# A change to a kernel

A Trainium2 kernel in raw Bass. Each change is traced through the code before it is run; then its result is given, and at the end why.

## The inputs

From the reference program:

~~~python
kernel_name = 'mk_adaln_attn_ffn_d1_seqx_r8_ba4d8b'
~~~

The reference program's inputs, by name, type and shape:

~~~text
x: float32 [8, 128, 512]
itok_B_0_23: int32 [8]
itok_B_4_50: int32 [8]
L0_cond_W: float32 [512, 512]
L0_cond_b: float32 [512]
L0_cond_lora_As: float32 [32, 512, 16]
L0_cond_lora_Bs: float32 [32, 16, 512]
L0_attn_scales_q: float32 [4, 4096]
L0_attn_scales_k: float32 [4, 1024]
L0_attn_scales_v: float32 [4, 1024]
L0_attn_scales_o: float32 [32, 512]
L0_attn_qw_q: int32 [512, 4096]
L0_attn_qw_k: int32 [512, 1024]
L0_attn_qw_v: int32 [512, 1024]
L0_attn_qw_o: int32 [4096, 512]
L0_cond2_A: float32 [64, 512, 16]
L0_cond2_B: float32 [64, 16, 512]
L0_ffn_gamma: float32 [512]
L0_ffn_beta: float32 [512]
L0_ffn_w1: float32 [512, 512]
L0_ffn_b1: float32 [512]
L0_ffn_w3: float32 [512, 512]
L0_ffn_b3: float32 [512]
~~~

## The kernel

This version passes the check below. Parts that the changes do not touch are left out, as marked.

~~~python
import concourse.bass as bass
from concourse import mybir
from contextlib import ExitStack
import numpy as np
F32 = mybir.dt.float32
F32R = mybir.dt.float32r
BF16 = mybir.dt.bfloat16
F16 = mybir.dt.float16
I32 = mybir.dt.int32
ALU = mybir.AluOpType
ACT = mybir.ActivationFunctionType
AX = mybir.AxisListType
P = 128
B = 8
D = 512
T = B * P
C = D // P
NH, NKV = 32, 8
REP = NH // NKV
R = 16
HALF = T // 2
HB = B // 2
# ... lines 23 to 35 left out
K_ID, K_COS, K_SIN, K_TRI, K_ONE, K_BLK = 0, P, 2 * P, 3 * P, 4 * P, 5 * P
# ... lines 37 to 50 left out
def build(nc, x, ids_a, ids_b, W, bias, lora_a, lora_b, sc_q, sc_k, sc_v, sc_o, qw_q, qw_k, qw_v, qw_o,
# ... lines 52 to 54 left out
    with ctx:
        ctx.enter_context(nc.allow_non_contiguous_dma(reason="a bias of 512 values, one per partition"))
        def sb(name, shape, dt=F32):
            return ctx.enter_context(nc.sbuf_tensor(name, shape, dt))
        def sem(name):
            return ctx.enter_context(nc.semaphore(name))
        consts = sb("consts", [P, K_END])
        ident, ones = consts[:, K_ID:K_ID + P], consts[:, K_ONE:K_ONE + P]
# ... lines 63 to 71 left out
        accT = sb("accT", [P, C, T])
        h_hi = sb("h_hi", [P, C, T], F16)
        h_lo = sb("h_lo", [P, C, T], F16)
        h_scaled = sb("h_scaled", [P, C, HALF])
# ... lines 76 to 96 left out
        so_cols = sb("so_cols", [P, NH, C])
        so_now = sb("so_now", [P, 2, C])
        part_out = sb("part_out", [P, T])
        sc_cols = sb("sc_cols", [P, NH + 2 * NKV, C])
# ... lines 101 to 115 left out
        ff_scale = sb("ff_scale", [P, 2, C])
        ff_inv = sb("ff_inv", [P, 2, C])
        ff_row = sb("ff_row", [P, 2, D])
# ... lines 119 to 122 left out
        low_bT = sb("low_bT", [P, C, P])
# ... lines 124 to 127 left out
        b3_col = sb("b3_col", [P, C])
# ... lines 129 to 132 left out
        lA = qT[:, 0, 0:C * P].rearrange("p (c n) -> p c n", c=C)
        lB = qT[:, 0, C * P:C * P + D]
        nA = qT[:, 1, 0:C * P].rearrange("p (c n) -> p c n", c=C)
        nB = qT[:, 1, C * P:C * P + D]
# ... lines 137 to 142 stand in the diff
        low_h = kT[:, 0:2 * P]
        q_flat = qT[:, :, :].rearrange("p a (b i) -> p (a b) i", i=D)
        y_ln = eight
        resid = [q_flat[:, b, :] for b in range(4)] + [WT[:, b, :] for b in range(4)]
# ... lines 147 to 157 left out
        pair = [ctx.enter_context(nc.psum_tensor(f"pair{n}", [P, 2, HALF], F32)) for n in range(3)]
        flow = [ctx.enter_context(nc.psum_tensor(f"flow{n}", [P, HALF], F32)) for n in range(2)]
        banks = [pair[n // 2][:, n % 2, :] for n in range(6)] + [flow[0][:, :], flow[1][:, :]]
# ... lines 161 to 165 left out
        d_sc, d_rows = sem("d_sc"), sem("d_rows")
# ... lines 167 to 173 left out
        scT_done, scT_kept = sem("scT_done"), sem("scT_kept")
# ... lines 175 to 183 left out
        diag_made, ffrow_done, ffrow_kept = sem("diag_made"), sem("ffrow_done"), sem("ffrow_kept")
# ... lines 185 to 188 left out
        step_done, act_drained, dve_drained = sem("step_done"), sem("act_drained"), sem("dve_drained")
# ... lines 190 to 196 left out
        exp_done, inv_done = sem("exp_done"), sem("inv_done")
        probs_done = [sem("probs0_done"), sem("probs1_done")]
        probsT_done, probsT_kept = sem("probsT_done"), sem("probsT_kept")
        pv_done, ctx_kept, ctx_split = sem("pv_done"), sem("ctx_kept"), sem("ctx_split")
# ... lines 201 to 206 stand in the diff
        squares_done = sem("squares_done")
        var_done, std_done, ln_done = sem("var_done"), sem("std_done"), sem("ln_done")
        scaled_done, b3_added = sem("scaled_done"), sem("b3_added")
        resT_done, res_kept = sem("resT_done"), sem("res_kept")
# ... lines 211 to 219 left out
        Q, K, V, O, VALUES = "q", "k", "v", "o", "values"
        PERIOD = [[(Q, 0), (O, 1), (Q, 1), (Q, 2), (Q, 3), (K, 0), (O, 2), (O, 3), (K, 1), (O, 0)],
                  [(Q, 0), (O, 1), (Q, 1), (Q, 2), (Q, 3), (K, 2), (O, 2), (O, 3), (K, 3), (O, 0)],
                  [(Q, 0), (O, 1), (Q, 1), (Q, 2), (Q, 3), (V, 0), (O, 2), (V, 1), (O, 3), (V, 2), (O, 0)],
                  [(Q, 0), (O, 1), (Q, 1), (Q, 2), (V, 3), (Q, 3), (O, 2), (VALUES, 0), (O, 3), (O, 0)]]
        STEPS = [(h, s) for h in range(REP) for s in PERIOD[h]]
        SKIPPED = 3
        ADDED_BY_DMA = (O, 3)
        def present(h, s, first, last):
            if first and h == 0 and s[0] == O and s[1] > 0:
                return False
            return not (last and (s[0] in (K, V, VALUES) or s[0] == Q and h >= 2))
        def added_by_dma(h, s, last):
            return s == ADDED_BY_DMA and h % REP < REP - 1 and not (last and h >= 2)
        def by_act(h, s, last):
            return s[0] != O and s[1] == 0 or added_by_dma(h, s, last)
        def dma_adds(g, h):
            return (REP - 1) * g + h
# ... lines 238 to 251 left out
        def drains_by(g, h, s, first, last):
            act = by_act(h, s, last and h >= 0)
            skipped = sum(by_act(0, (O, c), False) == act for c in range(1, C))
            group = ACT_GROUP if act else DVE_GROUP
            if h < 0:
                later = [t for t in PERIOD[h][PERIOD[h].index(s) + 1:] if by_act(h, t, False) == act]
                return group * g - (skipped + len(later))
            mine = [t for t in STEPS if present(*t, first, last) and by_act(*t, last) == act]
            done = mine.index((h, s)) + 1
            if first:
                return done
            return group * g + (done - skipped)
# ... lines 264 to 271 left out
        STEPS_LOOP = steps_by(NKV - 1, REP - 1, (O, 0), False, True)
        DRAINS_LOOP = drains_by(NKV - 1, REP - 1, (O, 0), False, True)
        Q_PAIRS = [pair[2], pair[1], pair[0], pair[2]]
        V_PAIRS = [pair[1], pair[0], pair[2], pair[1]]
        TAIL_PAIR = {1: 0, 2: 2, 3: 1}
        STRIP = 2 * R
        STRIPS = [slice(STRIP * q, STRIP * q + STRIP) for q in range(HB)]
# ... lines 279 to 281 left out
        LOW_ORDER = [2 * q + j for j in range(2) for q in range(HB)]
        def two_seqs(q):
            return slice(2 * q * P, (2 * q + 2) * P)
        SCALED = [banks[0], banks[2], banks[4], banks[6], banks[0], banks[2], banks[0], banks[2]]
        RESID = [banks[3], banks[7]] + [banks[4]] * (B - 2)
# ... lines 287 to 296 left out
        ROW_BANKS = [banks[7], banks[1]]
# ... lines 298 to 324 left out
        def flat(ap):
            return ap.rearrange("p f n -> p (f n)")
        def scale_slot(kind, n=0):
            return {K: 2, V: 3}.get(kind, n % 2)
        def seq(b):
            return slice(b * P, (b + 1) * P)
# ... lines 331 to 336 left out
        def _(sp):
# ... lines 338 to 395 left out
            def body(g, first, last, loads=True):
                for h in range(REP):
# ... lines 398 to 402 left out
                    if present(h, (Q, 3), first, last):
                        sp.wait_ge(dve_drained, drains_by(g, h, (Q, 3), first, last))
                        wait(sp, q_sin, 2 * n + 2)
                        swap(swap_q, raw_q, swapped_q)
                    if h == 1 and not last:
                        sp.wait_ge(dve_drained, drains_by(g, h, (K, 3), first, last))
# ... lines 409 to 430 left out
        def _(pool):
# ... lines 432 to 435 left out
            for j, s in enumerate((sc_k, sc_v)):
                pool.dma_start(sc_nat[0:C * NKV, (1 + j) * P:(2 + j) * P],
                             s.rearrange("g (h n) -> (g h) n", n=P)).then_inc(d_sc, 16)
            pool.dma_start(so_nat, sc_o).then_inc(d_sc, 16)
            pool.dma_start(bias_col[:, :], bias.rearrange("(c p) -> p c", p=P)).then_inc(d_bias, 16)
# ... lines 441 to 443 left out
            pool.tensor_copy(ident_h[:, :], ident).then_inc(half_made, 1)
            pool.wait_ge(scales_in_unit, 1)
            copy_scale(2, NH, early_scales)
            copy_scale(3, NH + NKV, early_scales)
            pool.tensor_copy(sc_now[:, 0:2, :], sc_cols[:, 0:2, :]).then_inc(early_scales, 1)
            def early_part(table, source, into, f, done):
                pool.tensor_tensor(per_seq(into[:, f, :]), per_seq(source), on_each_seq(table), ALU.mult).then_inc(done, 1)
            def early_add(count, f, target, parts, done):
                pool.wait_ge(early_cos, count)
                pool.wait_ge(early_sin, count)
                pool.tensor_tensor(target[:, half[f]], parts[0][:, f, :], parts[1][:, f, :], ALU.add).then_inc(done, 1)
# ... lines 455 to 460 left out
            early_part(cos, early_home(Q, 0), rope_c, 0, early_cos)
# ... lines 462 to 468 left out
            early_part(cos, early_home(Q, 1), rope_c, 1, early_cos)
# ... lines 470 to 475 left out
            copy_scale(0, 2, q_scale_set)
            def round_weights(k):
                pool.wait_ge(ff_top, k // 2 + 1)
                pool.tensor_scalar(w_nat[k], w_nat[k], ff_inv[:, k // C, k % C:k % C + 1], HALF_MAGIC, ALU.mult, ALU.add).then_inc(ff_rounded, 1)
# ... lines 480 to 486 stand in the diff
                for h in range(REP):
                    n = REP * g + h
                    ahead = not (last and h == 3)
                    def q_part(table, source, into, ready, done, f):
                        pool.wait_ge(*ready)
                        wait(pool, q_roped, 2 * n + f + 1)
                        pool.tensor_tensor(per_seq(into[:, f, :]), per_seq(source[:, f, :]), on_each_seq(table), ALU.mult).then_inc(done, 1)
                    def q_cosine(f):
                        ready = (early_added, 15) if first and h == 0 else (dve_drained, drains_by(g, h - 1, (Q, 3), first, last))
# ... lines 496 to 498 left out
                    def q_add(f):
                        pool.wait_ge(q_cos, 2 * n + f + 1)
                        pool.wait_ge(q_sin, 2 * n + f + 1)
                        pool.tensor_tensor(qT[:, (h + 1) % 2, half[f]], rope_c[:, f, :], rope_s[:, f, :], ALU.add).then_inc(q_roped, 1)
                    def k_cosine(f):
                        pool.wait_ge(swapped_k, 32 * g + 32)
                        pool.tensor_tensor(per_seq(raw_k[:, f, :]), per_seq(raw_k[:, f, :]), on_each_seq(cos), ALU.mult).then_inc(k_cos, 1)
                    def k_sine(f):
                        pool.wait_ge(swapped_k, 32 * g + 32)
                        pool.tensor_tensor(per_seq(swap_k[:, f, :]), per_seq(swap_k[:, f, :]), on_each_seq(sin), ALU.mult).then_inc(k_sin, 1)
                    def k_add(f):
# ... lines 510 to 512 left out
                        pool.tensor_tensor(kT[:, half[f]], raw_k[:, f, :], swap_k[:, f, :], ALU.add).then_inc(k_roped, 1)
                    def add_part(late):
                        _, c = ADDED_BY_DMA
                        if not added_by_dma(late, (O, c), last and late >= 0) or first and late <= 0:
                            return
                        pool.dma_start(accT[:, c, :], part_out[:, :], accum_op=ALU.add).then_inc(d_added, 16)
                    def normalise(f):
                        pool.wait_ge(inv_done, 2 * n + f + 1)
                        pr = per_seq(probs[:, 0, f, :])
                        pool.tensor_tensor(pr, pr, rowinv[:, f, :].unsqueeze(2).broadcast_to([P, HB, P]), ALU.mult).then_inc(probs_done[f], 1)
                    if h == 0 and not last:
                        copy_scale(2, NH + 1 + g, k_scale_set)
# ... lines 525 to 533 left out
                    if not (first and h == 0):
                        if not (first and h == 1):
                            pool.wait_ge(dve_drained, drains_by(g, h - 1, (O, 2), first, last))
                            if added_by_dma(h - 1, (O, 3), last and h >= 1):
                                pool.wait_ge(act_drained, drains_by(g, h - 1, (O, 3), first, last))
                                wait(pool, d_added, 16 * (dma_adds(g, h - 1) - 1))
                            if h == 1 or not added_by_dma(h - 1, (O, 3), last and h >= 1):
                                pool.wait_ge(dve_drained, drains_by(g, h - 1 if h != 1 else -1, (O, 3), first, last))
                        pool.tensor_copy(so_now[:, h % 2:h % 2 + 1, :], so_cols[:, bass.ds(n, 1), :]).then_inc(so_set, 1)
# ... lines 543 to 560 left out
                    if h == 0 and not last:
                        copy_scale(3, NH + NKV + 1 + g, v_scale_set)
# ... lines 563 to 568 left out
            for k in range(2 * C):
                spread_scale(k)
            pool.wait_ge(d_rows, 64)
            pool.wait_ge(low_centred, 1)
# ... lines 573 to 581 stand in the diff
            def add_residual(b):
                pool.wait_ge(ff_scaled[1], b + 1)
                pool.wait_ge(res_kept, b + 1)
                pool.tensor_tensor(y_out[b], probs[:, 0, b % 2, :], resid[b], ALU.add).then_inc(out_made, 1)
# ... lines 586 to 598 left out
        def _(act):
# ... lines 600 to 604 left out
            act.activation(std[:, 0:1], ident[:, 0:1], ACT.Exp).then_inc(table_set, 1)
            def keep_x(b, bank):
                act.wait_ge(xT_done, b + 1)
                act.activation(accT[:, :, seq(b)], bank.rearrange("p (c n) -> p c n", c=C), ACT.Copy).then_inc(xT_act, 1)
            def keep_W(c):
                act.wait_ge(WT_done, c + 1)
                act.activation(WT[:, :, seq(c)], banks[4 + c].rearrange("p (c n) -> p c n", c=C), ACT.Copy).then_inc(WT_act, 1)
# ... lines 612 to 615 left out
            def keep_weights(k):
                m, oc = k // C, k % C
                act.wait_ge(ffT_done, k // 2 + 1)
                act.activation(ffT[:, m, :, oc * P:(oc + 2) * P].rearrange("p c (k n) -> p c k n", k=2),
                               W_BANKS[k // 2].bitcast(F16).rearrange("p (k c n) -> p c k n", k=2, c=C),
                               ACT.Copy, bias=-HALF_ZERO).then_inc(ffT_kept, 1)
            def keep_upper(k):
# ... lines 623 to 628 left out
                act.activation(h_scaled[:, c, :], linear_bank(k), ACT.Identity, bias=bias_gained[:, c:c + 1],
                               scale=gain[:, 0:1]).then_inc(h_gained, 1)
                if k == HI_BY_ACT:
                    act.activation(h_hi[:, c, half[f]], linear_bank(k), ACT.Identity, bias=bias_gained[:, c:c + 1],
                                   scale=gain[:, 0:1]).then_inc(hi_by_act, 1)
            keep_x(4, banks[4])
            keep_x(6, banks[6])
            def dequant(dst, src, made):
                act.activation(dst, src, ACT.Copy, bias=-ZERO).then_inc(made, 1)
# ... lines 638 to 644 left out
            def early(kind, u, f, n=0):
                act.wait_ge(early_proj, 4 * u + 1)
                act.activation(early_home(kind, f), early_bank(u, 0), ACT.Copy,
                               scale=sc_now[:, scale_slot(kind, n), 0:1]).then_inc(early_first, 1)
            def early_wide(kind, u, into, n=0):
                act.wait_ge(early_proj, 4 * u + 1)
                act.activation(flat(raw(kind)[:, :, :]), flat(into[:, :, :]), ACT.Copy,
                               scale=sc_now[:, scale_slot(kind, n), 0:1]).then_inc(early_first, 1)
            def exps(n, f, bank):
                act.wait_ge(negmax_done, 2 * n + f + 1)
                for b in range(HB):
                    e = act.activation(probs[:, 0, f, seq(b)], bank[:, seq(b)], ACT.Exp,
                                       bias=negmax[:, f, b:b + 1], accum_out=rowsum[:, f, b:b + 1])
# ... lines 658 to 691 left out
            def body(g, first, last):
                for h in range(REP):
                    n = REP * g + h
                    def drain_first(kind, n):
                        act.wait_ge(step_done, steps_by(g, h, (kind, 0), first, last))
                        act.activation(flat(raw(kind)[:, :, :]), flat(pair[pair_of(h, (kind, 0), last, first)][:, :, :]), ACT.Copy,
                                       scale=sc_now[:, scale_slot(kind, h), 0:1]).then_inc(act_drained, 1)
                    def keep_turned(f):
                        act.wait_ge(probsT_done, 2 * n + f + 1)
                        act.activation(probsT[:, f, :], flow[f][:, :], ACT.Copy).then_inc(probsT_kept, 1)
# ... lines 702 to 706 left out
                    def keep_values():
                        act.wait_ge(step_done, steps_by(g, h, (VALUES, 0), first, last))
                        act.activation(v_flat, flat(pair[pair_of(h, (VALUES, 0))][:, :, :]), ACT.Copy).then_inc(act_drained, 1)
                    def seed_mask(f):
# ... lines 711 to 713 left out
                        act.activation(per_seq(flow[f][:, :]), on_each_seq(tri), ACT.Copy).then_inc(mask_seeded, 1)
                    def keep_upper_context(f):
                        act.wait_ge(pv_done, 2 * n + f + 1)
                        act.activation(ctx_hi[:, h % 2, half[f]], flow[f][:, :], ACT.Copy,
                                       scale=ctx_gain[:, 0:1]).then_inc(ctx_kept, 1)
                    def part_output():
                        _, c = ADDED_BY_DMA
                        if not present(h, (O, c), first, last) or not added_by_dma(h, (O, c), last):
                            return
                        act.wait_ge(step_done, steps_by(g, h, (O, c), first, last))
                        wait(act, d_added, 16 * (dma_adds(g, h) - 1))
                        wait(act, so_set, n)
                        act.activation(part_out[:, :], flat(pair[pair_of(h, (O, c), last, first)][:, :, :]), ACT.Copy,
                                       scale=so_now[:, (h - 1) % 2, c:c + 1]).then_inc(act_drained, 1)
                    def drain_query():
# ... lines 729 to 731 left out
                        drain_first(Q, n + 2)
                    def output_weights():
                        act.wait_ge(d_wo[h % 2], 16 * (2 * g + h // 2 + 1))
                        if not (first and h < 2):
                            act.wait_ge(step_done, steps_by(g, h - 1, (O, 3), first, last))
# ... lines 737 to 746 left out
                    if present(h, (Q, 0), first, last):
# ... lines 748 to 770 left out
                    if h == 3 and not last:
                        keep_values()
                    part_output()
                    seed_mask(1)
# ... lines 775 to 789 stand in the diff
            act.wait_ge(var_done, 1)
            act.activation(std[:, :], var[:, :], ACT.Sqrt).then_inc(std_done, 1)
            act.activation(y_inv[:, 1, 0:1], ident[:, 0:1], ACT.Gelu).then_inc(table_set, 1)
            def keep_residual(b):
                act.wait_ge(resT_done, b + 1)
                act.activation(resid[b], RESID[b], ACT.Copy).then_inc(res_kept, 1)
            def keep_yT(m, b):
                act.wait_ge(yT_done[m], b + 1)
                act.activation(y_qT[:, m, b % 2, :, :], turned_rows(m, b).rearrange("p (c n) -> p c n", c=C),
                               ACT.Copy, bias=-HALF_ZERO).then_inc(yT_kept[m], 1)
            def round_rows(m, b):
                act.wait_ge(top_found[m], b + 1)
                src = y_g[:, b % 2, :] if m else y_ln[b]
                act.activation(y_tmp[m][:, b % 2, :], src, ACT.Identity, bias=magic,
                               scale=y_inv[:, m, b:b + 1]).then_inc(rounded[m], 1)
# ... lines 805 to 810 left out
            keep_residual(0)
            keep_weights(6)
            keep_residual(1)
            round_rows(0, 0)
# ... lines 815 to 820 stand in the diff
            keep_residual(4)
            round_rows(0, 3)
            keep_yT(0, 2)
            keep_residual(5)
# ... lines 825 to 860 left out
        def _(dve):
# ... lines 862 to 868 left out
            dve.tensor_copy(ident_b[:, :], ident).then_inc(consts_made, 1)
            def find_scales(p):
                m, c = 2 * p // C, 2 * p % C
                src = (w1_nat, WT)[m][:, c:c + 2, :]
                scale, inv = ff_scale[:, m, c:c + 2], ff_inv[:, m, c:c + 2]
# ... lines 874 to 877 left out
                dve.reciprocal(inv, scale).then_inc(ff_top, 1)
            def keep_x(b, bank):
                dve.wait_ge(xT_done, b + 1)
                dve.tensor_copy(accT[:, :, seq(b)], bank.rearrange("p (c n) -> p c n", c=C)).then_inc(xT_dve, 1)
# ... lines 882 to 1019 left out
            def body(g, first, last):
                for h in range(REP):
# ... lines 1022 to 1028 left out
                    def drain(kind, j):
# ... lines 1030 to 1032 left out
                        if j == 1:
                            dve.wait_ge(act_drained, drains_by(g, 0 if kind == K else h, (kind, 0), first, last))
                        else:
                            at = {(K, 2): 0, (K, 3): 1, (V, 2): 2, (V, 3): 2}.get((kind, j), h)
                            dve.wait_ge(dve_drained, drains_by(g, at, (kind, j - 1), first, last))
                        into = flat(raw(kind)[:, :, :])
                        dve.scalar_tensor_tensor(out=into, in0=flat(pair[pair_of(h, (kind, j), last, first)][:, :, :]),
                                                 scalar=sc_now[:, scale_slot(kind, h), j:j + 1], in1=into,
                                                 op0=ALU.mult, op1=ALU.add).then_inc(dve_drained, 1)
                    def add_output(c):
                        if not present(h, (O, c), first, last) or added_by_dma(h, (O, c), last):
                            return
                        if c == 0:
                            dve.wait_ge(so_set, n + 1)
                        dve.wait_ge(step_done, steps_by(g, h, (O, c), first, last))
                        if added_by_dma(h - 1, (O, c), last and h > 0):
                            dve.wait_ge(d_added, 16 * dma_adds(g, h - 1))
                        elif not (first and (h == 0 or h == 1 and c > 0)):
                            dve.wait_ge(dve_drained, drains_by(g, h - 1, (O, c), first, last))
                        a = accT[:, c, :]
                        dve.scalar_tensor_tensor(out=a, in0=flat(pair[pair_of(h, (O, c), last, first)][:, :, :]),
                                                 scalar=so_now[:, (h if c == 0 else h - 1) % 2, c:c + 1],
                                                 in1=a, op0=ALU.mult, op1=ALU.add).then_inc(dve_drained, 1)
                    def split_context(f):
                        dve.wait_ge(ctx_kept, 2 * n + f + 1)
                        dve.scalar_tensor_tensor(out=ctx_lo[:, h % 2, half[f]], in0=flow[f][:, :], scalar=ctx_gain[:, 0:1],
                                                 in1=ctx_hi[:, h % 2, half[f]], op0=ALU.mult, op1=ALU.subtract).then_inc(ctx_split, 1)
# ... lines 1060 to 1074 left out
                    for j in range(1, C):
                        drain(*((V, 3) if h == 3 and j == 3 else (Q, j)))
# ... lines 1077 to 1081 left out
                    if h == 3:
                        drain(Q, 3)
# ... lines 1084 to 1096 left out
                    if last and h == 0:
                        dve.tensor_reduce(low_sum[:, 0:1], low_aT[:, :], AX.X, ALU.add).then_inc(low_summed, 1)
# ... lines 1099 to 1103 left out
                        drain(V, 2)
                    add_output(0)
                    if not (last and h >= 2):
                        inverse(n + 1, 0)
# ... lines 1108 to 1122 stand in the diff
                ins = dve.bn_stats(stats[:, b, :], banks[b])
                ins.then_inc(stats_done, 1)
            dve.wait_ge(stats_done, HB)
            for b in evens:
# ... lines 1127 to 1130 left out
            dve.tensor_scalar(by_parity[:, 0, :], moments[:, :, 1].rearrange("p (q j) -> p j q", j=2)[:, 0, :], EPS, None, ALU.add)
            dve.wait_ge(squares_done, HB)
            link(dve.tensor_scalar(by_parity[:, 1, :], squares[:, :], 1.0 / D, EPS, ALU.mult, ALU.add))
            dve.tensor_scalar(rstd[:, 2, :], var[:, :], 0.5, None, ALU.mult).then_inc(var_done, 1)
            dve.wait_ge(std_done, 1)
            link(dve.reciprocal(rstd[:, 0, :], std[:, :]))
            link(dve.tensor_tensor(rstd[:, 1, :], rstd[:, 0, :], rstd[:, 0, :], ALU.mult))
            link(dve.tensor_tensor(rstd[:, 1, :], rstd[:, 1, :], rstd[:, 2, :], ALU.mult))
            link(dve.tensor_scalar(rstd[:, 1, :], rstd[:, 1, :], -1.0, 1.5, ALU.mult, ALU.add))
            link(dve.tensor_tensor(rstd[:, 0, :], rstd[:, 0, :], rstd[:, 1, :], ALU.mult))
            dve.wait_ge(d_rows, 64)
            def norm(b):
                dve.wait_ge(scaled_done, b + 1)
                dve.scalar_tensor_tensor(out=y_ln[b], in0=SCALED[b], scalar=rstd[:, 0, LOW_ORDER[b]:LOW_ORDER[b] + 1], in1=rows[:, 1, :],
                                         op0=ALU.mult, op1=ALU.add).then_inc(ln_done, 1)
            def find_top(m, b):
# ... lines 1147 to 1152 left out
                link(dve.tensor_scalar(y_scale[:, m, b:b + 1], top, 1.0 / QMAX, TINY, ALU.mult, ALU.max))
                dve.reciprocal(y_inv[:, m, b:b + 1], y_scale[:, m, b:b + 1]).then_inc(top_found[m], 1)
            def scale_product(m, b):
# ... lines 1156 to 1161 left out
                dve.scalar_tensor_tensor(out=out, in0=layer_bank(m, b), scalar=y_scale[:, m, b:b + 1],
                                         in1=ff_row[:, m, :], op0=ALU.mult, op1=ALU.mult).then_inc(ff_scaled[m], 1)
            def add_residual(b):
                dve.wait_ge(ff_scaled[1], b + 1)
                dve.wait_ge(res_kept, b + 1)
                dve.tensor_tensor(y_out[b], probs[:, 0, b % 2, :], resid[b], ALU.add).then_inc(out_late, 1)
# ... lines 1168 to 1212 left out
        def _(pe):
# ... lines 1214 to 1217 left out
            def turn_x(b, bank):
# ... lines 1219 to 1221 left out
                for c in range(C):
                    mm = pe.transpose(bank[:, seq(c)], x_nat[b][:, seq(c)], ident)
                mm.then_inc(xT_done, 1)
            def lora_rows():
                for c in range(C):
                    tokens = accT[:, c, :].rearrange("p (j b n) -> p b j n", j=2, b=HB)
                    for q in range(HB):
                        mm = pe.matmul(banks[4][STRIPS[q], 0:2 * P].rearrange("p (j n) -> p j n", j=2), lA[:, c, STRIPS[q]],
# ... lines 1230 to 1232 left out
            def turn_W(o):
                pe.wait_ge(d_w[o], 16)
                for c in range(C):
                    mm = pe.transpose(banks[4 + o][:, seq(c)], W_nat[o][:, seq(c)], ident)
                mm.then_inc(WT_done, 1)
            def turn_scales():
# ... lines 1239 to 1245 left out
                for c in range(C):
                    a = P + 2 * C * NKV + NH * c
                    mm = pe.transpose(banks[6][:, a:a + NH], so_nat[:, seq(c)], ident[0:NH, 0:NH])
                mm.then_inc(scT_done, 1)
            def turn_weights(k):
# ... lines 1251 to 1253 left out
                for i in range(2):
                    for c in range(C):
                        mm = pe.transpose(bank[:, (i * C + c) * P:(i * C + c + 1) * P], halves(w_nat[k + i])[:, seq(c)], ident_h[:, :])
                mm.then_inc(ffT_done, 1)
            def linear_chunk(k, c):
                f, o = k // C, k % C
                return pe.matmul(linear_bank(k), WT[:, c, seq(o)], accT[:, c, half[f]], start=(c == 0), stop=(c == C - 1),
                                 skip_group_check=True)
            def linear(k):
                for c in range(C):
                    linear_chunk(k, c)
            def lora_round(f, s):
                wait(pe, strips_done, C * (HB * f + s))
                for o in range(C):
                    q = (o + s) % HB
                    mm = pe.matmul(linear_bank(C * f + o)[:, seq(q)], lB[STRIPS[q], seq(o)], uT[STRIPS[q], seq(f)],
                                   start=False, stop=True, skip_group_check=True)
                    mm.then_inc(strips_done, 1)
            def linear_part(k, b):
                pe.wait_ge(*kept_W(k))
                pe.wait_ge(xT_act, max(b, k) + 1)
                for c in range(C):
                    pe.matmul(linear_bank(k)[:, seq(b)], WT[:, c, seq(k)], accT[:, c, seq(b)],
                              start=(b == 0 and c == 0), stop=(c == C - 1), skip_group_check=True)
# ... lines 1278 to 1302 left out
            linear_chunk(5, 0)
            pe.wait_ge(peaks_made, 1)
            pe.transpose(banks[7][0:N_PEAKS, 0:P], peaks[:, :], ident).then_inc(peaks_turned, 1)
            linear_chunk(5, 1)
            pe.wait_ge(tops_made, 1)
            pe.matmul(banks[7][:, P:P + N_PEAKS], ones[0:N_PEAKS, :], peak_diag[:, :], start=True, stop=True).then_inc(tops_spread, 1)
            def linear_piece(k, b):
                pe.matmul(linear_bank(k)[:, seq(b)], WT[:, 0, seq(k - C)], accT[:, 0, seq(HB + b)], start=(b == 0), stop=False,
                          skip_group_check=True)
            pe.wait_ge(u_kept, 1)
# ... lines 1313 to 1320 stand in the diff
                    elif j == 0:
                        wait(pe, early_first, u)
                    else:
                        wait(pe, early_added, 3 * (u - 1) + j)
                    if u == 2:
                        pe.wait_ge(lo_made, C + j + 1)
                    w = {K: wkv[:, 0, j, :], V: wkv[:, 1, j, :]}.get(kind)
                    if w is None:
                        w = wq[:, n, j, :]
                    pe.matmul(early_bank(u, j), w, h_hi[:, j, half[f]], start=True, stop=False)
                    pe.matmul(early_bank(u, j), w, h_lo[:, j, half[f]], start=False, stop=True).then_inc(early_proj, 1)
            def scores(f, par, bank, masked=False):
                if not masked:
                    pe.matmul(bank, ident_b[:, :], on_each_seq(tri_b[:, :]), start=True, stop=False)
                for b in range(HB):
                    t = seq(HB * f + b)
                    mm = pe.matmul(bank[:, seq(b)], qT[:, par, t], kT[:, t], start=False, stop=(b == HB - 1), skip_group_check=masked)
                mm.then_inc(scores_done, 1)
            def turn_values(f, bank):
                for b in range(HB):
                    mm = pe.transpose(bank[:, seq(b)], raw_v[:, f, seq(b)], ident)
                mm.then_inc(vT_done, 1)
            def double_step(into, w, upper, lower):
                for f in range(2):
                    pe.matmul(into[:, f, :], w, upper[:, half[f]], start=True, stop=False)
                    mm = pe.matmul(into[:, f, :], w, lower[:, half[f]], start=False, stop=True)
                mm.then_inc(step_done, 1)
            def early_wide(kind, j, into):
                w = wkv[:, 1, j, :] if kind == V else wq[:, 1, j, :]
                for f in range(2):
                    pe.matmul(into[:, f, :], w, h_hi[:, j, half[f]], start=True, stop=False)
                    mm = pe.matmul(into[:, f, :], w, h_lo[:, j, half[f]], start=False, stop=True)
                mm.then_inc(early_proj, 1)
            for c in range(1, C):
                linear_chunk(4, c)
# ... lines 1356 to 1370 stand in the diff
            for c in range(1, C):
                mm = linear_chunk(7, c)
            mm.then_inc(base_done, 1)
            early_project(K, 2, 1)
            early_project(Q, 3, 1)
            pe.wait_ge(wq_made, 2)
            early_wide(Q, 0, Q_PAIRS[0])
            pe.wait_ge(early_first, 4)
            pe.wait_ge(early_added, 10)
            early_wide(Q, 1, Q_PAIRS[1])
# ... lines 1381 to 1384 left out
            early_wide(Q, 2, Q_PAIRS[2])
            pe.wait_ge(early_first, 5)
            early_wide(Q, 3, Q_PAIRS[3])
            pe.wait_ge(wv_made, 1)
            for j in range(3):
                pe.wait_ge(early_added, 13 + j)
                early_wide(V, j, V_PAIRS[j])
                if j == 0:
                    pe.wait_ge(d_na, 16 * 2 * B)
                    for c in range(C):
                        mm = pe.transpose(banks[7][:, seq(c)], nB[:, seq(c)], ident)
                    mm.then_inc(lowT_done, 1)
# ... lines 1397 to 1399 left out
            for c in range(C):
                mm = pe.transpose(banks[6][:, seq(c)], nA[:, c, :], ident)
            mm.then_inc(lowT_done, 1)
# ... lines 1403 to 1406 left out
            def body(g, first, last):
                for h in range(REP):
                    n = REP * g + h
                    def free_pair(kind, j):
                        before = before_on_pair(h, (kind, j), first, last)
                        if before is not None:
                            drained = act_drained if by_act(*before, last and before[0] >= 0) else dve_drained
                            pe.wait_ge(drained, drains_by(g, *before, first, last))
# ... lines 1415 to 1418 left out
                    def project(kind, j):
                        if not present(h, (kind, j), first, last):
                            return
                        if j == 0:
                            ready, count = {Q: (wq_made, n + 3), K: (wk_made, g + 2), V: (wv_made, g + 2)}[kind]
                            pe.wait_ge(ready, count)
                        w = {Q: wq[:, h % 2, j, :], K: wkv[:, 0, j, :], V: wkv[:, 1, j, :]}[kind]
                        free_pair(kind, j)
                        double_step(pair[pair_of(h, (kind, j), last, first)], w, h_hi[:, j, :], h_lo[:, j, :])
                    def output(c):
                        if not present(h, (O, c), first, last):
                            return
                        slot = (h if c == 0 else h - 1) % 2
                        if c == 0:
                            pe.wait_ge(wo_made, n + 1)
                            pe.wait_ge(ctx_split, 2 * n + 2)
                        free_pair(O, c)
                        double_step(pair[pair_of(h, (O, c), last, first)], wo[:, slot, seq(c)], ctx_hi[:, slot, :], ctx_lo[:, slot, :])
                    def turn_probs(f):
# ... lines 1438 to 1440 left out
                        for b in range(HB):
                            mm = pe.transpose(flow[f][:, seq(b)], probs[:, 0, f, seq(b)], ident)
                        mm.then_inc(probsT_done, 1)
                    def context(f):
                        if first and h == 0:
                            pe.wait_ge(v_kept, f + 1)
                        elif h == 0:
                            pe.wait_ge(act_drained, drains_by(g, -1, (VALUES, 0), first, last))
                        pe.wait_ge(probsT_kept, 2 * n + f + 1)
                        for b in range(HB):
                            mm = pe.matmul(flow[f][:, seq(b)], v_now[:, HB * f + b, :], probsT[:, f, seq(b)],
                                           start=(b == 0), stop=(b == HB - 1), skip_group_check=True)
                        mm.then_inc(pv_done, 1)
                    def values_ahead():
                        pe.wait_ge(dve_drained, drains_by(g, h, (V, 3), first, last))
                        free_pair(VALUES, 0)
                        into = pair[pair_of(h, (VALUES, 0))]
                        for f in range(2):
                            for b in range(HB):
                                mm = pe.transpose(into[:, f, seq(b)], raw_v[:, f, seq(b)], ident)
                        mm.then_inc(step_done, 1)
                    def scores_ahead(f):
# ... lines 1463 to 1466 left out
                        if last and h == 2:
                            pe.wait_ge(act_drained, drains_by(g, 1, (O, 3), first, last))
                        else:
                            pe.wait_ge(mask_seeded, 2 * REP * g + 2 * h + f + 1)
                        pe.wait_ge(q_roped, 2 * n + 2 + f + 1)
                        scores(f, (h + 1) % 2, score_bank(f, last and h == 2), seeded(h, last))
                    project(Q, 0)
                    if first and h == 0:
                        pe.wait_ge(early_added, 18)
                        for f in range(2):
                            turn_values(f, banks[4 + f])
                        pe.wait_ge(lowT_kept, 2)
# ... lines 1479 to 1485 stand in the diff
                        context(1)
# ... lines 1487 to 1492 stand in the diff
                        output(0)
                        continue
                    project(Q, 1)
                    turn_probs(0)
                    project(Q, 2)
                    project(*((V, 3) if h == 3 else (Q, 3)))
                    context(0)
                    project(*((K, 0), (K, 2), (V, 0), (Q, 3))[h])
                    turn_probs(1)
                    output(2)
# ... lines 1503 to 1509 left out
                    output(3)
                    scores_ahead(0)
                    if h < 3 and not (first and h == 0):
                        project(*((K, 1), (K, 3), (V, 2))[h])
# ... lines 1514 to 1540 stand in the diff
                seat = LOW_ORDER[b]
                pe.matmul(SCALED[b], low_h[STRIPS[seat // 2], seq(seat % 2)], low_gT[STRIPS[seat // 2], :], start=True, stop=True).then_inc(scaled_done, 1)
            def scaled_pair(p):
                pe.wait_ge(ln_done, 4 * p - 6)
                scaled_product(2 * p)
                scaled_product(2 * p + 1)
            def turn_residual(b):
                if b == 0:
                    pe.wait_ge(b3_added, C)
# ... lines 1550 to 1553 left out
                else:
                    pe.wait_ge(res_kept, b)
                for c in range(C):
                    mm = pe.transpose(RESID[b][:, seq(c)], accT[:, c, seq(LOW_ORDER[b])], ident)
                mm.then_inc(resT_done, 1)
            def turn_rows(m, b):
# ... lines 1560 to 1566 left out
                elif m == 1:
                    pe.wait_ge(res_kept, 1)
                for c in range(C):
                    mm = pe.transpose(turned_rows(m, b)[:, seq(c)], rounded_rows(m, b)[:, seq(c)], ident_h[:, :])
                mm.then_inc(yT_done[m], 1)
            def layer(m, b):
                pe.wait_ge(yT_kept[m], b + 1)
                if m == 0 and b >= 1:
                    pe.wait_ge(ff_scaled[0], b)
# ... lines 1576 to 1582 stand in the diff
                    mm = pe.matmul(layer_bank(m, b), y_qT[:, m, b % 2, c, :], ffT[:, m, c, :],
                                   start=(c == 0), stop=(c == C - 1))
                mm.then_inc(ff_done[m], 1)
            pe.wait_ge(low_scaled, 1)
# ... lines 1587 to 1591 left out
            pe.wait_ge(squares_done, HB - 1)
            turn_weights(4)
            turn_weights(6)
            scaled_pair(2)
# ... lines 1596 to 1601 stand in the diff
            turn_residual(4)
            turn_rows(0, 2)
            turn_residual(5)
            layer(0, 1)
# ... lines 1606 to 1652 left out
~~~

## The check

Each version is built for the chip and then run in the instruction-level simulator with its race detector on. The run must end, and the outputs must be finite and agree with the reference within bounds. A version can fail by a data race, a semaphore race, a deadlock, NaN or inf, wrong values, a read of memory that it has not written, or a refusal by the build. The simulator fills memory that was never written with NaN and refuses most reads of bytes that still belong to an earlier tile. The race detector takes semaphore waits and drains, with what follows from them, as order. Queue order serves between TensorE's matmuls and transposes, except in the row-tile case below; on another engine it does not order a compute instruction's write after an earlier compute instruction's read, whatever the distance. It also counts as data races, when nothing orders them, two engines on one PSUM bank and 32-partition quadrant, reads included; two matmuls from different row tiles of one tiling mode into one bank and quadrant; and two Pool instructions in which different Q7 cores both read or both write the same 16 partitions, the cores being counted from each operand's start partition. A wait on an engine's compute instruction covers its earlier compute instructions. Most reads of SBUF or PSUM bytes last written under another tensor's name are refused, padding included.

## Change 1, to the kernel above

~~~diff
--- before.py
+++ after.py
@@ -137,6 +137,7 @@
         uT = raw_v[:, 0, 0:2 * P]
         w_nat = [w1_nat[:, k, :] for k in range(C)] + [WT[:, k, :] for k in range(C)]
         diag = raw_k[:, :, :]
+        part_late = {1: part_out[:, :], 3: h_scaled[:, 0:2, :].rearrange("p f n -> p (f n)")}
         sc_nat = rope_c[:, 0, :]
         so_nat = rope_c[0:NH, 1, :]
         k_turned = probs[:, 1, :, :]
@@ -201,6 +202,7 @@
         mask_seeded = sem("mask_seeded")
         blank_made = sem("blank_made")
         d_added, part_made = sem("d_added"), sem("part_made")
+        part_kept = [sem("part1_kept"), sem("part3_kept")]
         so_set, mask_made, table_set = sem("so_set"), sem("mask_made"), sem("table_set")
         lowh_done, lowh_kept, low_done = sem("lowh_done"), sem("lowh_kept"), sem("low_done")
         low_summed, low_mean, low_centred, low_scaled = sem("low_summed"), sem("low_mean"), sem("low_centred"), sem("low_scaled")
@@ -480,7 +482,7 @@
             def spread_scale(k):
                 m, c = k // C, k % C
                 pool.wait_ge(ff_top, k // 2 + 1)
-                pool.tensor_scalar(diag[:, m, seq(c)], ident, ff_scale[:, m, c:c + 1], None, ALU.mult).then_inc(diag_made, 1)
+                pool.tensor_scalar(diag[:, m, seq(c)], ident, ff_scale[:, m, c:c + 1], 1.0, ALU.mult, ALU.mult).then_inc(diag_made, 1)
             pool.wait_ge(outputs_in_unit, 1)
             pool.tensor_copy(so_now[:, 0:1, :], so_cols[:, 0:1, :]).then_inc(so_set, 1)
             def body(g, first, last):
@@ -573,9 +575,10 @@
             pool.tensor_tensor(low_gT[:, :], low_aT[:, :], rows[:, 0, :], ALU.mult).then_inc(low_scaled, 1)
             round_weights(6)
             round_weights(7)
-            for c in (2, 3):
-                pool.wait_ge(lowh_done, HB * (c + 1))
-                pool.tensor_scalar(accT[:, c, :], accT[:, c, :], b3_col[:, c:c + 1], None, ALU.add).then_inc(b3_added, 1)
+            pool.wait_ge(lowh_done, HB * (C + 2))
+            pool.tensor_tensor(accT[:, 3, :], accT[:, 3, :], part_late[3], ALU.add).then_inc(part_made, 1)
+            pool.wait_ge(part_made, 1)
+            pool.tensor_scalar(accT[:, 3, :], accT[:, 3, :], b3_col[:, 3:4], 1.0, ALU.add, ALU.mult).then_inc(b3_added, 1)
             def add_bias(b):
                 pool.wait_ge(ff_scaled[0], b + 1)
                 pool.tensor_tensor(y_h[:, b % 2, :], y_h[:, b % 2, :], rows[:, 2, :], ALU.add).then_inc(b1_added, 1)
@@ -775,15 +778,24 @@
                     if h < REP - 1 and present(h + 1, (Q, 0), False, last) or h == REP - 1 and not last:
                         dequant_q(g + (h + 3) // REP, (h + 3) % REP)
             over_groups(act, body)
+            def keep_part(c, k):
+                act.wait_ge(step_done, STEPS_LOOP + c)
+                act.activation(part_late[c], flat(pair[TAIL_PAIR[c]][:, :, :]), ACT.Copy,
+                               scale=so_now[:, (NH - 1) % 2, c:c + 1]).then_inc(part_kept[k], 1)
+            def keep_scale_row(m):
+                act.wait_ge(ffrow_done, m + 1)
+                act.activation(ff_row[:, m, :], banks[7], ACT.Copy).then_inc(ffrow_kept, 1)
             keep_weights(0)
             keep_weights(2)
+            act.wait_ge(d_added, 16 * dma_adds(NKV - 1, 1))
+            keep_part(1, 0)
+            keep_part(3, 1)
             act.activation(std[:, 0:1], ident[:, 0:1], ACT.Sqrt).then_inc(table_set, 1)
             act.wait_ge(d_rows, 64)
-            for c in range(2):
-                act.wait_ge(ffrow_done, c + 1)
-                act.activation(ff_row[:, c, :], ROW_BANKS[c], ACT.Copy).then_inc(ffrow_kept, 1)
-                act.wait_ge(lowh_done, HB * (c + 1))
-                act.activation(accT[:, c, :], accT[:, c, :], ACT.Identity, bias=b3_col[:, c:c + 1]).then_inc(b3_added, 1)
+            act.wait_ge(lowh_done, HB * (C + 2))
+            act.activation(accT[:, 0, :], accT[:, 0, :], ACT.Identity, bias=b3_col[:, 0:1]).then_inc(b3_added, 1)
+            keep_scale_row(0)
+            act.activation(accT[:, 2, :], accT[:, 2, :], ACT.Identity, bias=b3_col[:, 2:3]).then_inc(b3_added, 1)
             for k in range(HB, B):
                 act.wait_ge(low_done, k + 1)
                 act.activation((rope_c, rope_s)[k % 2][:, k // 2 % 2, :], banks[LOW_ORDER[k]], ACT.Square, accum_out=squares[:, k - HB:k - HB + 1]).then_inc(squares_done, 1)
@@ -815,6 +827,7 @@
             keep_residual(2)
             keep_yT(0, 0)
             round_rows(0, 1)
+            keep_scale_row(1)
             keep_residual(3)
             round_rows(0, 2)
             keep_yT(0, 1)
@@ -1108,15 +1121,17 @@
                     if not (last and h >= 2):
                         maxima(n + 1, 1)
             over_groups(dve, body)
-            for i, c in enumerate(range(1, C)):
-                dve.wait_ge(step_done, STEPS_LOOP + i + 1)
-                dve.wait_ge(dve_drained, drains_by(NKV - 1, REP - 1, (O, c), False, True))
-                a = accT[:, c, :]
-                dve.scalar_tensor_tensor(out=a, in0=flat(pair[TAIL_PAIR[c]][:, :, :]), scalar=so_now[:, (NH - 1) % 2, c:c + 1],
-                                         in1=a, op0=ALU.mult, op1=ALU.add).then_inc(dve_drained, 1)
-            dve.wait_ge(lowh_done, HB * C)
+            dve.wait_ge(step_done, STEPS_LOOP + 2)
+            dve.wait_ge(dve_drained, drains_by(NKV - 1, REP - 1, (O, 2), False, True))
+            a = accT[:, 2, :]
+            dve.scalar_tensor_tensor(out=a, in0=flat(pair[TAIL_PAIR[2]][:, :, :]), scalar=so_now[:, (NH - 1) % 2, 2:3],
+                                     in1=a, op0=ALU.mult, op1=ALU.add).then_inc(dve_drained, 1)
+            dve.wait_ge(lowh_done, HB * (C + 2))
             dve.tensor_tensor(low_h.rearrange("p (j n) -> p j n", j=2), flow[0][:, 0:2 * P].rearrange("p (j n) -> p j n", j=2),
                               parity.unsqueeze(2).broadcast_to([P, 2, P]), ALU.mult).then_inc(lowh_kept, 1)
+            dve.wait_ge(d_rows, 64)
+            dve.scalar_tensor_tensor(out=accT[:, 1, :], in0=part_late[1], scalar=b3_col[:, 1:2],
+                                     in1=accT[:, 1, :], op0=ALU.add, op1=ALU.add).then_inc(b3_added, 1)
             evens = [LOW_ORDER[k] for k in range(HB)]
             for k, b in enumerate(evens):
                 dve.wait_ge(low_done, k + 1)
@@ -1313,8 +1328,8 @@
             for s in range(HB):
                 lora_round(0, s)
                 linear_piece(4, s)
-            def early_project(kind, u, f, n=0):
-                for j in range(C):
+            def early_project(kind, u, f, n=0, only=range(C)):
+                for j in only:
                     if u == 2:
                         pe.wait_ge(early_first, 2)
                         pe.wait_ge(early_added, 6)
@@ -1356,15 +1371,21 @@
             pe.wait_ge(gain_made, 1)
             for c in range(2, C):
                 linear_chunk(5, c)
+            pe.wait_ge(scT_kept, 4)
+            linear_chunk(6, 0)
             pe.wait_ge(lo_made, C)
             pe.wait_ge(wk_made, 1)
             early_project(K, 0, 0)
+            linear_chunk(7, 0)
             pe.wait_ge(wq_made, 1)
-            early_project(Q, 1, 0)
-            pe.wait_ge(scT_kept, 4)
-            linear_chunk(6, 0)
-            linear_chunk(7, 0)
-            for s in range(HB):
+            early_project(Q, 1, 0, only=[0, 1])
+            lora_round(1, 0)
+            linear_chunk(6, 1)
+            early_project(Q, 1, 0, only=[2])
+            lora_round(1, 1)
+            linear_chunk(6, 2)
+            early_project(Q, 1, 0, only=[3])
+            for s in range(2, HB):
                 lora_round(1, s)
                 if s < HB - 1:
                     linear_chunk(6, s + 1)
@@ -1479,7 +1500,8 @@
                     output(1)
                     if last and h >= 2:
                         output(2)
-                        output(3)
+                        if h == 2:
+                            output(3)
                         turn_probs(0)
                         turn_probs(1)
                         context(0)
@@ -1487,6 +1509,7 @@
                         scores_ahead(0)
                         scores_ahead(1)
                         if h == 3:
+                            output(3)
                             pe.wait_ge(exp_done, 2 * NH)
                             turn_weights(0)
                             turn_weights(2)
@@ -1514,27 +1537,42 @@
                     output(0)
                     scores_ahead(1)
             over_groups(pe, body)
-            for c in range(1, C):
+            def last_output(c):
                 if TAIL_PAIR[c] == 2:
                     pe.wait_ge(ffT_kept, 2)
                 here = [t for t in STEPS if present(*t, False, True) and pair_of(*t, True) == TAIL_PAIR[c]]
                 pe.wait_ge(dve_drained, drains_by(NKV - 1, *[t for t in here if not by_act(*t, True)][-1], False, True))
                 slot = (NH - 1) % 2
                 double_step(pair[TAIL_PAIR[c]], wo[:, slot, seq(c)], ctx_hi[:, slot, :], ctx_lo[:, slot, :])
-            for c in range(C):
-                pe.wait_ge(dve_drained, DRAINS_LOOP + c)
+            def low_rank(c, source, first=False, final=False):
                 for q in range(HB):
-                    mm = pe.matmul(flow[0][STRIPS[q], 0:2 * P], low_bT[:, c, STRIPS[q]], accT[:, c, two_seqs(q)],
-                                   start=(c == 0), stop=(c == C - 1), skip_group_check=True)
+                    mm = pe.matmul(flow[0][STRIPS[q], 0:2 * P], low_bT[:, c, STRIPS[q]], source[:, two_seqs(q)],
+                                   start=first, stop=final, skip_group_check=True)
                     mm.then_inc(lowh_done, 1)
-                if c == 1 or c == 2:
-                    pe.wait_ge(diag_made, C * c)
-                    pe.matmul(ROW_BANKS[c - 1], ones, diag[:, c - 1, :], start=True, stop=True).then_inc(ffrow_done, 1)
+            def scale_row(m):
+                pe.wait_ge(diag_made, C * (m + 1))
+                pe.matmul(banks[7], ones, diag[:, m, :], start=True, stop=True).then_inc(ffrow_done, 1)
+            pe.wait_ge(dve_drained, drains_by(NKV - 1, REP - 1, (O, 1), False, True))
+            low_rank(1, accT[:, 1, :], first=True)
+            last_output(1)
+            pe.wait_ge(dve_drained, drains_by(NKV - 1, REP - 1, (O, 3), False, True))
+            low_rank(3, accT[:, 3, :])
+            last_output(2)
+            pe.wait_ge(dve_drained, DRAINS_LOOP)
+            low_rank(0, accT[:, 0, :])
+            last_output(3)
+            pe.wait_ge(part_kept[0], 1)
+            low_rank(1, part_late[1])
+            pe.wait_ge(dve_drained, DRAINS_LOOP + 1)
+            low_rank(2, accT[:, 2, :])
+            pe.wait_ge(part_kept[1], 1)
+            low_rank(3, part_late[3], final=True)
+            scale_row(0)
             pe.wait_ge(lowh_kept, 1)
             pe.wait_ge(low_centred, 1)
             for b in LOW_ORDER:
-                if b in (1, 7):
-                    pe.wait_ge(ffrow_kept, 2)
+                if b == 7:
+                    pe.wait_ge(ffrow_kept, 1)
                 pe.matmul(banks[b], low_h[STRIPS[b // 2], seq(b % 2)], low_aT[STRIPS[b // 2], :],
                           start=True, stop=True).then_inc(low_done, 1)
             def scaled_product(b):
@@ -1576,7 +1614,7 @@
                 if m == 1 and b == 0:
                     pe.wait_ge(ln_done, HB)
                 if m == 1 and b == 1:
-                    pe.wait_ge(res_kept, 2)
+                    pe.wait_ge(ffrow_kept, 2)
                 if m == 1 and b >= 2:
                     pe.wait_ge(ff_scaled[1], b - 1)
                 for c in range(C):
@@ -1596,6 +1634,8 @@
             turn_residual(2)
             pe.wait_ge(ffT_kept, 4)
             turn_rows(0, 0)
+            pe.wait_ge(res_kept, 2)
+            scale_row(1)
             turn_residual(3)
             layer(0, 0)
             turn_rows(0, 1)
~~~

### Trace

1. Hunks in order.
 - Views: `part_late` maps 1 to `part_out` and 3 to `h_scaled[:, 0:2, :]`; a pair of semaphores `part_kept` is added.
 - Pool: `spread_scale` gains a second scalar 1.0. The `b3` adds on chunks 2 and 3 become a part add and bias on chunk 3, using `part_made`.
 - Act: `keep_part`, `keep_scale_row`, bias on chunks 0 and 2, and a second `keep_scale_row(1)` after `round_rows(0, 1)`.
 - DVE: the tail keeps only chunk 2, then adds part and bias on chunk 1.
 - PE early: `only=` on `early_project`; chunks of `linear` 6 and 7 and `lora_round(1, ·)` are interleaved.
 - PE last group: `output(3)` for h == 3 moves after the contexts.
 - PE tail: `last_output`, `low_rank` and `scale_row` on `pair`, `flow[0]`, `banks[7]`; `layer(1, 1)` waits `ffrow_kept` 2; `scale_row(1)` goes before `turn_residual(3)`.

2. Shapes. `h_scaled` is [128, 4, 512] F32, so its first two planes flatten to 1024 columns, which is T. `part_out` is [128, 1024]. Each pair flattens to 2 × 512 = 1024. Act reads PSUM and writes SBUF in FP32, and Pool touches only SBUF. The added 1.0 operands multiply by one, so these are legal and neutral in value.

3. Does the low-rank sum still hold every term? The order is `low_rank(1, accT)`, `(3, accT)`, `(0)`, `(1, part)`, `(2)`, `(3, part)`. Chunks 1 and 3 are split into the sum so far plus the last head's part; by linearity that is the same product. Four strips per call give 4 × 6 = 24 increments of `lowh_done`, which equals `HB * (C + 2)`. Each strip is one 32-partition quadrant. The first call has `start=True` in each, clearing only that quadrant's bits; the other five add.

4. Residual and bias. Chunk 0 gets Act's bias. Chunk 1 gets part + b3 + accT on DVE. Chunk 2 gets its part on DVE, then Act's bias. Chunk 3 gets part, then bias, on Pool. Each bias add comes after `lowh_done` 24, so low-rank reads see no bias, as before. `b3_added` counts 1 + 2 + 1 = 4 = C, satisfying `turn_residual(0)`.

5. Counts of the tail. `step_done` rises to STEPS_LOOP + 1, + 2, + 3 for outputs 1, 2, 3; `keep_part(1, 0)` waits + 1, DVE + 2, `keep_part(3, 1)` + 3. DVE's only tail drain makes `dve_drained` DRAINS_LOOP + 1, which PE asks before `low_rank(2, ...)`. These agree.

6. Can `part_out` be overwritten while a DMA reads it? `dma_adds(7, 1)` is 3·7 + 1 = 22, so Act waits for 352. Heads 2 and 3 of the last group are not added by DMA, so 22 is the final count. The Trainium skill's DMA page says only the full increment means all data landed; this is the full count.

7. Is `so_now[:, 1, 1:2]` set before `keep_part(1, 0)` reads it? The old tail ran on DVE after `add_output(0)`, which waits `so_set` 32. Act has no such wait here. For chunk 3, PE waits DRAINS_LOOP before `last_output(3)`, so that read is covered. For chunk 1, `last_output(1)` is issued before that wait. Another path exists: Act's `keep_upper_context(1)` waits `pv_done`, hence PE's turned probabilities, hence (through a wait left out) Pool's `normalise(0)` of head 31. If that follows the `so_now` copy in Pool's program, the copy is covered. The calls of `normalise` are left out. The copy waits on drains of head slot 2, while DVE makes the reciprocals after the preceding `add_output(0)` in ordinary trips, so the copy being earlier than `normalise(0)` is likely, though not shown.

8. PSUM in the tail. Pair 0 is read by Act and PE waits `part_kept[0]`; pair 2 by DVE, with DRAINS_LOOP + 1; pair 1 by Act, with `part_kept[1]`. All precede the products into `banks[0]` to `banks[5]`. `flow[0]` is read by DVE, and `lowh_kept` closes it. Bank 7 takes `scale_row(0)`; its earlier reader `split_context(1)` is covered by `ctx_split` 64 in `output(0)`. The product for b = 7, last in LOW_ORDER, waits `ffrow_kept` 1. Bank 1 no longer holds a row, so dropping b = 1 from that wait loses nothing.

9. Accesses to `accT`. Chunk 1 on DVE, chunks 0 and 2 on Act and chunk 3 on Pool all wait `lowh_done` 24, behind every low-rank read and the part waits on PE. Pool's two instructions on chunk 3 have a `part_made` wait between them. No other increment of it is printed. DVE's `wait_ge(d_rows, 64)` stands before `b3_col`.

10. `scale_row(1)`. RESID[1] is `banks[7]`; PE waits `res_kept` 2 first. Act's order is `keep_residual(2)`, `keep_yT(0, 0)`, `round_rows(0, 1)`, `keep_scale_row(1)`, `keep_residual(3)`. PE issues `turn_rows(0, 0)` and then the row before `turn_residual(3)`, so no printed cycle appears. `layer(1, 1)` waits `ffrow_kept` 2. Does `scale_product(1, 0)` read an unset `ff_row[:, 1, :]`? `layer(1, 0)` waits `yT_kept[1]`, whose Act instruction needs `turn_rows(1, 0)` and sits later in Act's queue, so the row is covered. `diag` is raw_k and its second plane is now read later; whether another view reuses raw_k by then lies in omitted lines.

11. Moved `output(3)`. For h == 3 the issue order of outputs stays 1, 2, 3, 0, so step counts hold. The danger is DVE standing in `add_output(3)` before making the reciprocals of head 31 that `turn_probs` needs. Those DVE lines are omitted; no cycle is shown.

12. Early interleave. `linear_chunk(6, 0)` and `(7, 0)` both precede `lora_round(1, 0)`, so their bank bits are freshly started. Chunks of 6 run 0, 1, 2, then 3 in the s = 2 trip; every lora round 0 to 3 occurs once. `lora_round` waits `C * (HB * f + s)` = 16, 20, 24, 28, ordering row tiles between rounds. `early_project(Q, 1, 0)` covers j = 0, 1, 2, 3 with unchanged waits. `scT_kept` 4 is now asked before the K projection; the writers of that count are omitted, but early drains need `sc_now` from the turned scales anyway.

13. `h_scaled` as part 3. Its printed writer `keep_upper` is on Act itself; early readers feed `h_lo`, whose `lo_made` PE has waited on before `step_done`. PE reads the part after `part_kept[1]`, Pool after `lowh_done` 24. The tensor name is unchanged.

14. Weighing: no printed line proves a fault. The riskiest access is Act's read of `so_now` in `keep_part(1, 0)`, probably closed through `normalise(0)`, `pv_done` and `act.wait_ge(pv_done, 2 * n + f + 1)`. Next is a hidden DVE order around the moved `output(3)`. The forecast is a pass, with a data race as the leading alternative.

Verdict before the run: it passes the check (chance of passing: 68 in 100).

### Result

The version failed with a data race.

~~~text
RaceCondition: Single-core race (core 0)
READ(so_now) without proper synchronization with prior op WRITE(so_now) which is Pool instruction #394, but this READ is only synchronized with Pool instructions through #393.
Prior Instruction I-1099 :  PL TensorCopy wait:S[dve_drained]>=230 out=[dt.float32@so_now_set+4:[[8, 128], [1, 4]]] in=[dt.float32@so_cols_set+124:[[128, 128], [1, 4]]]  update:S[so_set]++1
Current Instruction I-1830 : ACT Activation wait:S[step_done]>=309 out=[dt.float32@part_out_set:[[1024, 128], [1, 1024]]] in=[dt.float32@pair0_set:[[1024, 128], [1, 1024]], 0, dt.float32@so_now_set+5:[[8, 128], [1, 1]], 0] func=ActivationFunctionType.Copy  update:S[part1_kept]++1
~~~

## Trying a fix

Step 7 found this access. `keep_part(1, 0)`, I-1830 at `step_done` 309, reads `so_now`; Pool #394, I-1099, wrote it after `dve_drained` 230, and Act is ordered only through #393. Act needs the copy's own count, `so_set` 32; one wait there also covers `keep_part(3, 1)`.

~~~diff
--- before.py
+++ after.py
@@ -789,4 +789,5 @@
             keep_weights(2)
             act.wait_ge(d_added, 16 * dma_adds(NKV - 1, 1))
+            act.wait_ge(so_set, NH)
             keep_part(1, 0)
             keep_part(3, 1)
~~~

The first copy and one copy for each later head bring `so_set` to NH = 32, so the wait covers the last write and no later increment exists. Pool's copy needs only earlier DVE drains, and DVE already waits for the same count in `add_output(0)`, so a deadlock is unlikely. The remaining risk is a second fault behind this one, such as reuse of `diag` before the later `scale_row(1)`. Chance of passing: 79 in 100.

The patched version passed the check.

The pass confirms that the wait for `so_set` at NH closes the race and deadlocks nothing; the patched version was not run on a chip. It cures the fault and adds no more order than the read needs. Act may now stand waiting for Pool's last copy before `keep_part(1, 0)`, and no part of the change is lost. The reuse of `diag` named in the forecast rested on left-out lines and was no fault under the check. The change's hunks passed together; none was tested alone.

## Why change 1 failed

The deciding rule comes from the check: a read on another engine needs a wait whose order reaches the write itself. Before the change the tail read stood on DVE after `add_output(0)`, whose `dve.wait_ge(so_set, n + 1)` protected it. The step that Act waits for needs `last_output(1)`, which PE issues before its wait on `DRAINS_LOOP`. The Trainium skill's overview calls unsynchronised concurrent access a real hazard, so a chip could scale by head 29's values (not run).

The trace in hindsight. Step 7 reached the exact read and noted "Act has no such wait here", then closed it as "likely, though not shown", assuming that the copy precedes `normalise(0)` of head 31 in Pool's program. The message refutes any such cover.

The support offered did not carry either. It spoke of ordinary trips, and the printed `if not (last and h >= 2):` skips `inverse(n + 1, 0)` for head 31. Even in an ordinary trip's place, reciprocals made after `add_output(0)` of head 30 would stand behind `so_set` n + 1 = 31, while the copy for head 31 is the 32nd. The copy's own waits on earlier drains bound how early it runs, not how late.

The printed code gave the hint: `part_output` carries `wait(act, so_set, n)` for the same kind of Act read, and it returns early in the last group's heads 2 and 3. `keep_part` had no counterpart, and no printed line ordered the pair.

Step 14 named this access as the riskiest and still forecast a pass. The hidden DVE order around the moved `output(3)`, named second, stands unchanged in the patched version and was no fault under the check.

To carry over. When a read moves to another engine, list the waits that the old engine's earlier instructions gave it, and check that the new engine's waits, directly or through another engine's waits, cover the same write, here the copy that brings `so_set` to 32 and not to 31.
